# A change to a kernel

A Trainium2 kernel in raw Bass. Each change is traced through the code before it is run; then its result is given, and at the end why.

## The inputs

The reference program's inputs, by name, type and shape:

~~~text
L0_attn_x: float32 [4, 1024, 128]
L0_attn_time_decay: float32 [1, 1, 128]
L0_attn_time_first: float32 [1, 1, 128]
L0_attn_time_mix_k: float32 [1, 1, 128]
L0_attn_time_mix_v: float32 [1, 1, 128]
L0_attn_time_mix_r: float32 [1, 1, 128]
L0_attn_Wk: float32 [128, 128]
L0_attn_Wv: float32 [128, 128]
L0_attn_Wr: float32 [128, 128]
L0_attn_Wo: float32 [128, 128]
L0_ffn_w_gate: int32 [384, 128]
L0_ffn_w_up: int32 [384, 128]
L0_ffn_w_down: int32 [128, 384]
L1_attn_Wq: float32 [128, 128]
L1_attn_bq: float32 [128]
L1_attn_Wk: float32 [128, 128]
L1_attn_bk: float32 [128]
L1_attn_Wv: float32 [128, 128]
L1_attn_bv: float32 [128]
L1_attn_Wo: float32 [128, 128]
L1_attn_bo: float32 [128]
L1_ffn_ln_gamma: float32 [128]
L1_ffn_ln_beta: float32 [128]
L1_ffn_abel_w: float32 [128, 128]
L1_ffn_abel_b: float32 [128]
L1_ffn_moe_gate_w: float32 [128, 8]
L1_ffn_moe_gate_b: float32 [8]
L1_ffn_ew1: float32 [8, 128, 256]
L1_ffn_eb1: float32 [8, 256]
L1_ffn_ew2: float32 [8, 256, 128]
L1_ffn_eb2: float32 [8, 128]
L1_ffn_gens: float32 [3, 128, 128]
L1_ffn_gc_w: float32 [256, 1]
L1_ffn_gc_b: float32 [1]
~~~

## The kernel

This version passes the check below. Parts that the changes do not touch are left out, as marked.

~~~python
from contextlib import ExitStack
import concourse.bass as bass
from concourse import mybir
ALU = mybir.AluOpType
ACT = mybir.ActivationFunctionType
F32 = mybir.dt.float32
F16 = mybir.dt.float16
BF16 = mybir.dt.bfloat16
I32 = mybir.dt.int32
U32 = mybir.dt.uint32
AX = mybir.AxisListType
RMAX = bass.bass_isa.ReduceOp.max
P = 128
TILES = 4
# ... lines 15 to 17 left out
QSCALE = 1.0 / 127.0
WS = 64.0
# ... lines 20 to 27 left out
    before = [v for v in range(u) if MM1_BANK[v] == MM1_BANK[u]]
# ... lines 29 to 31 left out
def after(eng, sem, count):
    if isinstance(count, int) and count <= 0:
        return
    eng.wait_ge(sem, count)
# ... lines 36 to 39 left out
class Chain:
    def __init__(self, eng, sem, per_chunk=0):
        self.eng, self.sem, self.per_chunk = eng, sem, per_chunk
# ... lines 43 to 45 left out
    def link(self, instruction, wait=None):
        instruction.then_inc(self.sem, 1)
        self.n += 1
        if wait:
            wait(self.eng, self.sem, self.base + self.n)
        else:
            self.eng.wait_ge(self.sem, self.base + self.n)
    def close(self):
        assert self.n == self.per_chunk, (self.n, self.per_chunk)
def pipeline(eng, first, chunks, step, led=False):
    if not led:
        step(first - 1, 1, True, False, False)
    step(first, 0, True, True, False)
    with eng.Fori(0, (chunks - 2) // 2) as m:
        step(2 * m + (first + 1), 1, True, True, True)
# ... lines 61 to 66 stand in the diff
    step(first, 0, True, True, True, False)
    with eng.Fori(0, (chunks - 4) // 2) as m:
        step(2 * m + (first + 1), 1, True, True, True, True)
        step(2 * m + (first + 2), 0, True, True, True, True)
    step(first + chunks - 3, 1, True, True, True, True)
    step(first + chunks - 2, 0, False, True, True, True)
    step(first + chunks - 1, 1, False, False, True, True)
    step(first + chunks, 0, False, False, False, True)
class Arena:
    def __init__(self, whole):
        self.whole, self.used = whole, 0
    def take(self, dims, dt=F32, parts=P):
# ... lines 79 to 82 left out
        view = self.whole[0:parts, self.used:self.used + words]
        self.used += words
        assert self.used <= self.whole.shape[1], self.used
# ... lines 86 to 92 left out
def macaron_kernel(nc, ins, out):
    B, T, C = ins["L0_attn_x"].shape
    TOK = B * T
    NCH = TOK // CH
    NT = TOK // P
    HB = ins["L0_ffn_w_gate"].shape[0] // P
    E, _, EH = ins["L1_ffn_ew1"].shape
    EB = EH // P
    NU = E * EB
# ... lines 102 to 104 left out
    with ctx:
# ... lines 106 to 108 left out
        def sem(name):
            return ctx.enter_context(nc.semaphore(name))
        psum = ctx.enter_context(nc.psum_tensor("bank", [P, 8 * CH], F32))
        bank = [psum[:, i * CH:(i + 1) * CH] for i in range(8)]
        X = sb("X", [P, NT * P])
# ... lines 114 to 116 left out
        spare = sb("spare", [P, 4])
# ... lines 118 to 123 left out
        rstd = sb("rstd", [P, NT])
# ... lines 125 to 127 left out
        rr = sb("rr", [P, NT])
        nbias2 = sb("nbias2", [P, NT])
        keep = sb("keep", [P, NT])
        shift = sb("shift", [P, NT])
# ... lines 132 to 137 left out
        abhi = sb("abhi", [P, P], F16)
        ablo = sb("ablo", [P, P], F16)
# ... lines 140 to 142 left out
        abel_b = sb("abel_b", [P, 1])
# ... lines 144 to 154 left out
        gc12 = sb("gc12", [P, 1])
# ... lines 156 to 171 left out
        Z = sb("Z", [P, 2, CH])
# ... lines 173 to 175 left out
        f0.xhi = a.take([2, CH], F16)
        f0.xlo = a.take([2, CH], F16)
# ... lines 178 to 199 left out
        tm.r0 = a.take([CH])
        tm.t = a.take([CH])
# ... lines 202 to 207 stand in the diff
        sm.wa = a.take([4, P])
        sm.ew1 = a.take([NU, P])
        sm.ew2 = a.take([NU, P])
        sm.ab = a.take([P])
# ... lines 212 to 215 left out
        sm.rr = a.take([NROT, 2 * P])
# ... lines 217 to 219 left out
        sm.blkT = a.take([NU // TILES, CH])
        sm.bias = a.take([CH], parts=3)
# ... lines 222 to 225 left out
        mo = Buffers()
        mo.xn = a.take([CH])
        mo.xhi = a.take([2, CH], F16)
        mo.xlo = a.take([2, CH], F16)
        mo.wB = a.take([2, E, CH])
        mo.hw = a.take([4, CH])
        mo.hhi = a.take([8, CH], F16)
        mo.hlo = a.take([8, CH], F16)
        mo.ab = a.take([2, CH])
        mo.dm = a.take([CH])
        mo.g0 = a.take([2, CH])
        mo.gs = a.take([CH])
        mo.r = a.take([CH])
        mo.lgs = a.take([TILES, E])
        mo.top = a.take([TILES, E])
        mo.topi = a.take([TILES, E], U32)
        mo.topf = a.take([TILES, E])
        mo.dtop = a.take([TILES])
        mo.th = a.take([TILES])
        mo.eq = a.take([2, TILES, E])
# ... lines 246 to 251 stand in the diff
        fl.xT = a.take([CH])
        fl.qk = a.take([2, 2 * CH])
# ... lines 254 to 315 left out
        S0.bias = S0.pool
        S0.bias_rows = sem("setup_bias_rows")
        S0.place = sem("setup_place")
        LN = Semaphores()
        LN.var = sem("norm_var")
        LN.dve = sem("norm_dve")
        LN.pool = sem("norm_pool")
        LN.rstd = sem("norm_rstd")
        LN.bn = sem("norm_bn")
        FF = Semaphores()
        FF.z = sem("ffn_z")
        FF.tr = sem("ffn_tr")
        FF.x = sem("ffn_x")
        FF.xhi = sem("ffn_xhi")
        FF.xlo = sem("ffn_xlo")
# ... lines 331 to 340 left out
        TM.tr = sem("mix_tr")
# ... lines 342 to 360 left out
        MO = Semaphores()
        MO.z = sem("moe_z")
        MO.tr = sem("moe_tr")
        MO.x = sem("moe_x")
        MO.own = sem("moe_own")
        MO.xhi = sem("moe_xhi")
        MO.xlo = sem("moe_xlo")
        MO.xn = sem("moe_xn")
        MO.logits = sem("moe_logits")
        MO.dtop = sem("moe_dtop")
        MO.th = sem("moe_th")
# ... lines 372 to 378 stand in the diff
        MO.gelu = sem("moe_gelu")
        MO.wd = sem("moe_wd")
        MO.wB = [sem(f"moe_wB{k}") for k in range(E // 2)]
        MO.hw = sem("moe_hw")
        MO.hhi = sem("moe_hhi")
        MO.hlo = sem("moe_hlo")
        MO.mm2 = sem("moe_mm2")
        MO.dm = sem("moe_dm")
        MO.gate = sem("moe_gate")
        MO.tg = sem("moe_tg")
        MO.zadd = sem("moe_zadd")
        MO.m = sem("moe_m")
        MO.g0 = sem("moe_g0")
        MO.gs = sem("moe_gs")
        MO.r = sem("moe_r")
        MO.rT = sem("moe_rT")
        FL = Semaphores()
        FL.z = sem("flow_z")
        FL.tr = sem("flow_tr")
# ... lines 398 to 441 left out
        CREDIT = 1
        def wait_apart(eng, sem, count, word=0):
            eng.wait_ge(sem, count)
            eng.memset(spare[:, word:word + 1], 0.0)
        def tile_of(c, t, number):
            return t * NCH + c if number in STRIDED else c * TILES + t
        def chunk_cols(view, chunks, number):
            if number in STRIDED:
                return view.rearrange("p (b n) -> p b n", b=TILES)[:, :, chunks]
            return view[:, chunks.start * TILES:chunks.stop * TILES]
        def stages(eng, ffn0, mixing, experts, flow, ahead):
            eng.wait_ge(S0.consts, N_CONST)
            eng.wait_ge(S0.x_first, 16)
            eng.wait_ge(S0.x_rest, 16 * (NCH - 1))
# ... lines 456 to 458 left out
            eng.wait_ge(FF.x, NCH + CREDIT)
            mixing(TM, 0, 2)
            ahead(FF, NCH, 3)
            eng.wait_ge(TM.x, NCH + CREDIT)
            ffn0(FF, NCH, 3)
            ahead(MO, 0, 4)
            eng.wait_ge(FF.x, 2 * NCH + CREDIT)
            eng.wait_ge(S0.flo, NU // TILES + 1)
# ... lines 467 to 473 stand in the diff
            experts(MO, NCH, 6)
        stored = ctx.enter_context(nc.semaphore("stored"))
        x_tiles = ins["L0_attn_x"].rearrange("b (t p) c -> p (b t) c", p=P)
        out_tiles = out.rearrange("b (t p) c -> p (b t) c", p=P)
        X3 = X[:, :].rearrange("p (t c) -> p t c", c=P)
        wrows = nc.dram_tensor("wrows", [2, E, CH], F32).ap()
        out_parts = out.rearrange("b (n p) c -> p b n c", p=P)
        X4 = X[:, :].rearrange("p (b n c) -> p b n c", b=TILES, c=P)
        block = ctx.enter_context(nc.Block())
        @block.sync
        def _(sp):
            sp.dma_start(sm.G, ins["L1_ffn_gens"].rearrange("r p c -> p r c")).then_inc(S0.w_gens, 16)
            for k, name in enumerate(("gate", "up")):
                sp.dma_start(sm.wi[:, k, :].rearrange("p (j d) -> p j d", d=P),
                             ins[f"L0_ffn_w_{name}"].rearrange("(j p) d -> p j d", p=P)).then_inc(S0.w_ffn0, 16)
            sp.dma_start(sm.wi[:, 2, :], ins["L0_ffn_w_down"]).then_inc(S0.w_ffn0, 16)
            sp.dma_start(X3[:, 0:TILES, :], x_tiles[:, 0:TILES, :]).then_inc(S0.x_first, 16)
            for k, name in enumerate(("Wk", "Wv", "Wr", "Wo")):
                sp.dma_start(sm.wa[:, k, :], ins[f"L0_attn_{name}"]).then_inc(S0.w_attn0, 16)
# ... lines 493 to 499 left out
            for half in (slice(0, NU // 2), slice(NU // 2, NU)):
                sp.dma_start(sm.ew2[:, half, :], ew2_rows[:, half, :]).then_inc(S0.w_ew2, 16)
# ... lines 502 to 515 left out
            for dst, src in moe_loads:
                sp.dma_start(dst, src).then_inc(S0.w_moe, 16)
            for k, name in enumerate(("Wq", "Wk", "Wv", "Wo")):
                sp.dma_start(fw[:, k, :], ins[f"L1_attn_{name}"]).then_inc(S0.w_flow, 16)
            for k, name in enumerate(("bq", "bk", "bv", "bo")):
                for r in range(3):
                    sp.dma_start(sm.bias[r:r + 1, k * P:(k + 1) * P],
                                 ins[f"L1_attn_{name}"].rearrange("(o c) -> o c", o=1)).then_inc(S0.w_flow, 16)
            def routes(c):
                sp.wait_ge(MO.wT, c + 1)
                for k in range(E // 2):
                    after(sp, MO.wB[k], 16 * c)
                sp.dma_start(wrows[c % 2], mo.wT[0:E, c % 2, :]).then_inc(MO.wd, 16)
                sp.wait_ge(MO.wd, 16 * (c + 1))
                after(sp, MO.hw, NU * (c - 1))
                for k in range(E // 2):
                    sp.dma_start(mo.wB[:, c % 2, 2 * k:2 * k + 2, :],
                                 wrows[c % 2, 2 * k:2 * k + 2, :].partition_broadcast(P)).then_inc(MO.wB[k], 16)
            for c in range(NCH):
                routes(c)
            routes(NCH)
# ... lines 537 to 543 stand in the diff
        def _(pool):
            def setup():
                pool.memset(ident[:, :], 0.0).then_inc(S0.pool, 1)
# ... lines 547 to 605 left out
            def rstd_part(S, number, n):
                def link(instruction):
                    norm_chain.link(instruction)
                chunks = (slice(0, 1), slice(1, NCH - 1), slice(NCH - 1, NCH))[n]
# ... lines 610 to 614 left out
                if S is MO:
                    link(pool.tensor_tensor(part(r2), part(rstd), part(rstd), ALU.mult))
# ... lines 617 to 619 left out
                    link(pool.tensor_tensor(part(rr), part(rstd), part(v2), ALU.mult))
                    link(pool.tensor_tensor(part(nbias2), part(nmean), part(rr), ALU.mult))
                    link(pool.tensor_scalar(part(keep), part(rstd), 0.5, 1.0, ALU.mult, ALU.add))
                    link(pool.tensor_scalar(part(shift), part(nbias), 0.5, None, ALU.mult))
                pool.memset(pool_spare[:, :], 0.0).then_inc(LN.rstd, 1)
# ... lines 625 to 631 left out
            def ahead(S, first, number):
                for n in range(1 if number == 1 else 0, 3):
                    pool.wait_ge(LN.var, 2 * number - (n < 2))
# ... lines 635 to 640 stand in the diff
                        for j in range(HB):
                            u = HB * p + j
                            pool.wait_ge(S.hhi, HB * i + j + 1)
                            pool.tensor_tensor(f0.hlo[:, u, :], f0.h[:, u % 2, :], f0.hhi[:, u, :],
                                               ALU.subtract).then_inc(S.hlo, 1)
                        if number == FOLD.stage and not lag:
                            low_fold((0, 1))
                        if number == FOLD.stage and not lead:
                            low_fold((2, 3))
                pipeline(pool, first, NCH, step, led=number == 1)
            def mixing(S, first, number):
                pool.wait_ge(S.init, 1)
                def step(i, p, far, lead, mid, lag):
                    o = p * CH
                    if mid:
                        e1 = tm.ex[:, 4 * p + 2, :]
                        pool.wait_ge(S.ex, 2 * i + 2)
                        pool.wait_ge(S.scans, 2 * i + 1)
                        pool.tensor_tensor(tm.n2, e1, tm.SB[:, o:o + CH], ALU.mult).then_inc(S.n12, 1)
                        pool.wait_ge(S.scans, 2 * i + 2)
                        pool.tensor_tensor(tm.n1, e1, tm.SA[:, o:o + CH], ALU.mult).then_inc(S.n12, 1)
                        pool.wait_ge(S.n12, 2 * i + 2)
                        pool.wait_ge(S.e2v, i + 1)
                        pool.tensor_tensor(tm.num, tm.n1, tm.e2v, ALU.add).then_inc(S.num, 1)
                        pool.wait_ge(S.num, 3 * i + 1)
                        pool.wait_ge(S.sr, i + 1)
                        pool.tensor_tensor(tm.ns, tm.num, tm.sr[:, p, :], ALU.mult).then_inc(S.num, 1)
                        pool.wait_ge(S.num, 3 * i + 2)
                        pool.wait_ge(S.dex, 2 * i + 2)
# ... lines 670 to 676 stand in the diff
                        pool.tensor_tensor(mo.hlo[:, u % 8, :], mo.hw[:, u % 4, :], mo.hhi[:, u % 8, :],
                                           ALU.subtract).then_inc(S.hlo, 1)
                    for u in range(NU):
                        if mid:
                            low(u)
                pipeline(pool, first, NCH, step)
            def flow(S, first, number):
                pool.wait_ge(S0.bias_rows, CH // (2 * P) + 2 * TILES)
# ... lines 685 to 723 left out
        def _(act):
            A = act.activation
            def setup():
                act.wait_ge(S0.gtp, 1)
                A(sm.GT.rearrange("p a b -> p (a b)"), bank[6][:, 0:NROT * P], ACT.Copy).then_inc(S0.gt, 1)
                for k in range(3):
                    act.wait_ge(S0.trf, k + 1)
                    A(f0hi[:, k, :], bank[k][:, 0:HB * P], ACT.Copy).then_inc(S0.f0hi, 1)
# ... lines 732 to 740 left out
                for r in range(NROT):
                    act.wait_ge(S0.gtp, r + 2)
                    A(sm.rr[:, r, P:2 * P], bank[5 + r][:, P:2 * P], ACT.Copy).then_inc(S0.gt, 1)
                act.wait_ge(FF.tr, 1)
                A(f0.xhi[:, 0, :], bank[0][:, :], ACT.Copy).then_inc(FF.xhi, 1)
                act.wait_ge(S0.w_moe, 16 * N_MOE)
                act.wait_ge(S0.folds, 1)
                A(ew1hi[:, :, :], sm.ew1, ACT.Identity, scale=gamma_s[:, 0:1]).then_inc(S0.e1hi, 1)
                A(abhi[:, :], sm.ab, ACT.Identity, scale=gamma_s[:, 0:1]).then_inc(S0.e1hi, 1)
            def fold_a():
                act.wait_ge(S0.small, 1)
                A(sm.eb2T, bank[FOLD.m][:, 0:E], ACT.Copy).then_inc(S0.eb2T, 1)
                for g in range(NU // TILES):
                    act.wait_ge(S0.ft, g + 1)
                    A(sm.blkT[:, g, :], bank[FOLD.turn[g]][:, :], ACT.Copy).then_inc(S0.fT, 1)
                    if g == 0:
                        act.wait_ge(S0.mtp, 1)
                        A(sm.MT, bank[FOLD.m][:, 0:P], ACT.Copy).then_inc(S0.mt, 1)
                    if g == 1:
                        act.wait_ge(S0.mtp, 2)
                        A(sm.R, bank[FOLD.m][:, 0:P], ACT.Copy).then_inc(S0.mt, 1)
            def fold_b():
                for g in range(NU // TILES):
# ... lines 764 to 766 left out
                    A(sm.blkT[:, g, :], bank[FOLD.out[g % 2]][:, :], ACT.Copy, scale=WS).then_inc(S0.fhi, 1)
                act.wait_ge(S0.fm, NU // TILES + 1)
                act.wait_ge(S0.consts, N_CONST)
                A(ebw[0:E, :], bank[FOLD.small][0:E, P:2 * P], ACT.Copy, scale=WS).then_inc(S0.fhi, 1)
            def normalise(c, zp, sem, first, number, tiles=range(TILES)):
                scale, bias = (rr, nbias2) if number in (4, 6) else (rstd, nbias)
                if tiles[0] == 0 and isinstance(c, int) and c < first + 2:
                    early = 0 if c > first else 1 if number == 5 else 2
                    act.wait_ge(LN.rstd, 3 * number - early)
                for t in tiles:
                    tile = tile_of(c - first, t, number)
                    last = A(Z[:, zp, t * P:(t + 1) * P], X[:, bass.ds(tile * P, P)], ACT.Identity,
                             bias=bias[:, bass.ds(tile, 1)], scale=scale[:, bass.ds(tile, 1)])
                if tiles[-1] == TILES - 1:
                    last.then_inc(sem, 1)
# ... lines 782 to 784 left out
            def ffn0(S, first, number):
                def step(i, p, lead, mid, lag):
                    def low(j):
                        act.wait_ge(S.h, HB * i + j + 1)
                        A(f0.hhi[:, HB * p + j, :], f0.h[:, (HB * p + j) % 2, :], ACT.Copy).then_inc(S.hhi, 1)
                    for j in range(HB):
                        if lead and mid and j == HB - 1:
                            act.wait_ge(S.tr, i + 2)
                            A(f0.xhi[:, 1 - p, :], bank[0][:, :], ACT.Copy).then_inc(S.xhi, 1)
                        if mid:
                            act.wait_ge(S.gu, HB * i + j + 1)
                            A(f0.sg[:, (HB * p + j) % 2, :], bank[1 + (HB * p + j) % 2][:, :], ACT.Silu,
                              scale=QSCALE).then_inc(S.sg, 1)
                        if lead and mid and j == 0:
                            normalise(i + 1, 1 - p, S.z, first, number)
                        if mid and j:
                            low(j - 1)
                        if lag and j == 1:
                            act.wait_ge(S.down_mm, i)
                            A(f0.y, bank[5][:, :], ACT.Copy).then_inc(S.y, 1)
                        if lead and not mid and j == HB - 1:
                            act.wait_ge(S.tr, i + 2)
                            A(f0.xhi[:, 1 - p, :], bank[0][:, :], ACT.Copy).then_inc(S.xhi, 1)
                    if mid:
                        low(HB - 1)
                pipeline(act, first, NCH, step, led=number == 1)
            def mixing(S, first, number):
                def step(i, p, far, lead, mid, lag):
                    n = 1 - p
                    def decays(m):
                        act.wait_ge(S.d, 2 * (i + 1) + m + 1)
                        for k, sign in enumerate((-1.0, 1.0) if m == 0 else (1.0, -1.0)):
                            A(tm.rl[:, 2 * m + k, :], tm.d[:, m, :], ACT.Relu, scale=sign).then_inc(S.rl, 1)
# ... lines 818 to 820 left out
                        A(tm.ex[:, 4 * n + 2 * m:4 * n + 2 * m + 2, :], tm.rl[:, 2 * m:2 * m + 2, :], ACT.Exp,
                          scale=-1.0).then_inc(S.ex, 1)
# ... lines 823 to 827 left out
                    if far:
                        act.wait_ge(S.tr, i + 3)
                        after(act, S.kv, 3 * (i + 2))
                        o = 1 + p * CH
                        A(tm.XN[:, o:o + CH], bank[0][:, :], ACT.Copy).then_inc(S.xn, 1)
# ... lines 833 to 836 left out
                    if mid:
# ... lines 838 to 840 left out
                        A(tm.r0, tm.lnd, ACT.Exp, scale=-1.0).then_inc(S.dex, 1)
                    if mid and not lead:
                        fold_b()
                    if lead:
                        if lag:
                            act.wait_ge(S.num, 3 * i - 1)
                        act.wait_ge(S.kv, 3 * (i + 1) + 2)
# ... lines 848 to 854 stand in the diff
                        A(mo.hhi[:, u % 8, :], mo.hw[:, u % 4, :], ACT.Copy).then_inc(S.hhi, 1)
                    for u in range(NU):
                        if mid:
                            act.wait_ge(S.mm1, NU * i + u + 1)
                            A(bank[MM1_BANK[u]][:, :], bank[MM1_BANK[u]][:, :], ACT.Gelu, scale=1.0 / WS,
# ... lines 860 to 886 stand in the diff
                    after(act, S.out, c)
                    A(fl.oT, bank[4], ACT.Copy).then_inc(S.oT, 1)
                for i in range(-1, NCH + 1):
# ... lines 890 to 893 left out
                    if a < NCH:
                        act.wait_ge(S.tr, a + 1)
                        after(act, S.vp, a)
                        A(fl.xT, bank[1], ACT.Copy).then_inc(S.xT, 1)
                    if now:
                        act.wait_ge(S.pr2, b + 1)
                        A(fl.cum2, psum[:, 3 * CH:5 * CH], ACT.Copy).then_inc(S.snap2, 1)
                        act.preload_act_table_set("natural_log_exp_and_others")
                        act.wait_ge(S.con, b + 1)
                        A(fl.cs, fl.con[:, TILES * HEADS:2 * TILES * HEADS], ACT.Exp, scale=place_inv[:, b:b + 1])\
# ... lines 904 to 915 left out
                    if a < NCH:
# ... lines 917 to 919 left out
                        A(fl.v[:, a % 3, :], bank[0], ACT.Copy).then_inc(S.v, 1)
                    if now:
                        act.wait_ge(S.rc, b + 1)
                        A(fl.cum3, bank[3][:, 0:TILES * HEADS], ACT.Copy).then_inc(S.snap3, 1)
                    if a + 1 < NCH:
                        normalise(a + 1, (a + 1) % 2, S.z, first, number)
                    if a < NCH:
                        act.wait_ge(S.pr, a + 1)
                        A(fl.cum1, psum[:, CH:3 * CH], ACT.Copy).then_inc(S.snap1, 1)
                    if now:
                        act.wait_ge(S.qqTp, b + 1)
                        after(act, S.oTp, b - 1)
                        A(fl.qqT[:, b % 2, :], bank[3], ACT.Copy).then_inc(S.qqT, 1)
# ... lines 933 to 936 left out
        def _(dve):
            TS, TT, STT = dve.tensor_scalar, dve.tensor_tensor, dve.scalar_tensor_tensor
            flat = "p a b -> p (a b)"
            halves = "p (a b) -> p a b"
            def setup():
                dve.wait_ge(S0.w_gens, 16)
                TS(sm.G, sm.G, 0.5 ** SQUARINGS, None, ALU.mult).then_inc(S0.g, 1)
# ... lines 944 to 950 left out
                TS(rest[:, :], tvec[:, 2:5], -1.0, 1.0, ALU.mult, ALU.add).then_inc(S0.rest, 1)
# ... lines 952 to 954 left out
                for n, k in enumerate(range(TAYLOR - 1, 0, -1)):
                    for r in range(NROT):
# ... lines 957 to 960 left out
                        else:
                            dve.tensor_copy(sm.rr[:, r, 0:P], bank[5 + r][:, 0:P]).then_inc(S0.rot, 1)
# ... lines 963 to 972 left out
                for i in range(SQUARINGS):
# ... lines 974 to 981 left out
                    if i == SQUARINGS - 3:
                        dve.wait_ge(S0.w_moe, 16 * N_MOE)
                        TS(gamma_s[:, :], gamma[:, :], WS, None, ALU.mult).then_inc(S0.folds, 1)
# ... lines 985 to 987 left out
                dve.wait_ge(FF.xhi, 1)
                TT(f0.xlo[:, 0, :], bank[0][:, :], f0.xhi[:, 0, :], ALU.subtract).then_inc(FF.xlo, 1)
# ... lines 990 to 1017 left out
            def variances(number, last):
                chunks = slice(NCH - 1, NCH) if last else slice(1 if number == 1 else 0, NCH - 1)
                dve.wait_ge(LN.bn, NCH * number - 1 - (not last))
                variance_of(chunks, number if number == 6 else 0, LN.var)
            def variance_of(chunks, number, sem):
# ... lines 1023 to 1026 left out
                TT(m, col(1), col(4), ALU.subtract).then_inc(LN.dve, 1)
                TT(v, col(2), col(5), ALU.add).then_inc(LN.dve, 1)
                norm_chain.n += 2
                link(STT(out=nm, in0=col(1), scalar=-1.0, in1=col(4), op0=ALU.mult, op1=ALU.subtract))
                TS(nm, nm, 0.5, None, ALU.mult).then_inc(LN.dve, 1)
# ... lines 1032 to 1043 left out
            def finish_x(c, first, in0, scalar, sem, count):
                add_to_x(c, first, in0, scalar, sem)
                wait_apart(dve, sem, count)
                tile_stats(c - first)
            def ffn0(S, first, number):
                if first == 0:
                    dve.memset(spare[:, 1:2], 0.0).then_inc(S.x, CREDIT)
                def step(i, p, lead, mid, lag):
                    if lag and not mid:
                        variances(number + 1, False)
                    if mid:
                        for j in range(HB):
                            if lead and j == HB - 1:
                                dve.wait_ge(S.xhi, i + 2)
                                TT(f0.xlo[:, 1 - p, :], bank[0][:, :], f0.xhi[:, 1 - p, :], ALU.subtract)\
                                    .then_inc(S.xlo, 1)
                            u = (HB * p + j) % 2
                            dve.wait_ge(S.sg, HB * i + j + 1)
                            after(dve, S.hlo, HB * i + j - 1)
                            STT(out=f0.h[:, u, :], in0=bank[3 + u][:, :], scalar=QSCALE, in1=f0.sg[:, u, :],
                                op0=ALU.mult, op1=ALU.mult).then_inc(S.h, 1)
                    if mid and not lag and number == FOLD.stage:
                        fold_a()
                    if lead and not mid:
                        dve.wait_ge(S.xhi, i + 2)
                        TT(f0.xlo[:, 1 - p, :], bank[0][:, :], f0.xhi[:, 1 - p, :], ALU.subtract)\
                            .then_inc(S.xlo, 1)
                    if lag:
                        dve.wait_ge(S.down, i)
                        finish_x(i - 1, first, bank[7][:, :], 0.5 * QSCALE, S.x, i + CREDIT)
                pipeline(dve, first, NCH, step, led=number == 1)
            def mixing(S, first, number):
# ... lines 1076 to 1081 left out
                dve.memset(spare[:, 1:2], 0.0).then_inc(S.x, CREDIT)
                def step(i, p, far, lead, mid, lag):
# ... lines 1084 to 1121 left out
                    if lag:
                        dve.wait_ge(S.out, i)
                        finish_x(i - 1, first, bank[7][:, :], -1.0, S.x, i + CREDIT)
# ... lines 1125 to 1131 stand in the diff
                    n = 1 - p
# ... lines 1133 to 1138 stand in the diff
                            dve.wait_ge(S.gelu, NU * i + u + 1)
                            if u % (2 * EB) == 0:
                                dve.wait_ge(S.wB[u // (2 * EB)], 16 * i + 16)
# ... lines 1142 to 1164 stand in the diff
                                op1=ALU.mult).then_inc(S.m, 1)
# ... lines 1166 to 1172 stand in the diff
                                        gate_b4[:, :, :], ALU.add), wait_apart)
                            for t in range(TILES):
# ... lines 1175 to 1177 left out
                               ALU.subtract).then_inc(S.dtop, 1)
                            for t in range(TILES):
# ... lines 1180 to 1191 stand in the diff
                            own.close()
                            TT(mo.wd, mo.wd, mo.sum, ALU.add).then_inc(S.wpair, 1)
                        if lag and u == 13:
# ... lines 1195 to 1204 stand in the diff
                pipeline(dve, first, NCH, step)
            def flow(S, first, number):
                G = TILES * HEADS
                def turn(c, b):
# ... lines 1209 to 1219 left out
                    dve.tensor_reduce(fl.o1[:, c % 2, b * P:(b + 1) * P],
                                      fl.prod[:, b % 2, :].rearrange("p (x d) -> p x d", d=HD), AX.X, ALU.add)\
# ... lines 1222 to 1233 left out
                for i in range(-1, NCH + 1):
# ... lines 1235 to 1266 left out
                    if a < NCH:
# ... lines 1268 to 1274 left out
                        TS(fl.rn, fl.r1, place[:, a:a + 1], None, ALU.mult).then_inc(S.rn, 1)
# ... lines 1276 to 1281 left out
        def _(pe):
            mm, tr = pe.matmul, pe.transpose
            def three(dst, whi, wlo, xhi, xlo, start=True, stop=True):
                mm(dst, whi, xhi, start=start, stop=False, skip_group_check=True)
                mm(dst, whi, xlo, start=False, stop=False, skip_group_check=True)
                return mm(dst, wlo, xhi, start=False, stop=stop, skip_group_check=True)
            def setup():
# ... lines 1289 to 1308 left out
                for r in range(NROT):
                    pe.wait_ge(S0.rot, NROT * (TAYLOR - 1) + r + 1)
                    tr(bank[5 + r][:, P:2 * P], rot(r), ident[:, :]).then_inc(S0.gtp, 1)
# ... lines 1312 to 1361 left out
            def ffn0(S, first, number):
                def step(i, p, lead, mid, lag):
                    for j in range(HB):
                        if mid:
                            if j == 0:
                                pe.wait_ge(S.xlo, i + 1)
                            b = (HB * p + j) % 2
                            after(pe, S.h, HB * i + j - 1)
                            cols = slice(j * P, (j + 1) * P)
                            for k, dst in ((0, bank[1 + b]), (1, bank[3 + b])):
                                last = three(dst[:, :], f0hi[:, k, cols], f0lo[:, k, cols], f0.xhi[:, p, :],
                                             f0.xlo[:, p, :])
                            last.then_inc(S.gu, 1)
                        if lag and j == 1:
                            pe.wait_ge(S.hlo, HB * i)
                            for m in range(HB):
                                u = HB * (1 - p) + m
                                w = slice(m * P, (m + 1) * P)
                                last = three(bank[5][:, :], f0hi[:, 2, w], f0lo[:, 2, w], f0.hhi[:, u, :],
                                             f0.hlo[:, u, :], start=(m == 0), stop=(m == HB - 1))
                            last.then_inc(S.down_mm, 1)
                        if lead and j == 1:
                            turn_chunk(Z, 1 - p, S.z, i + 2, S.tr)
                    if lag:
                        pe.wait_ge(S.y, i)
                        after(pe, S.x, i - 1 + CREDIT)
                        for t in range(TILES):
                            tok = slice(t * P, (t + 1) * P)
                            last = tr(bank[7][:, tok], f0.y[:, tok], ident[:, :])
                        last.then_inc(S.down, 1)
# ... lines 1392 to 1394 left out
                def step(i, p, far, lead, mid, lag):
                    if mid and not lead:
                        pe.wait_ge(S.xn, NCH)
                        pe.wait_ge(S.d, 2 * NCH)
                        pe.wait_ge(S.sr, NCH)
                        pe.wait_ge(S.e2v, NCH - 1)
                        fold_a()
                    if far:
                        turn_chunk(Z, p, S.z, i + 3, S.tr)
                    if lag:
                        pe.wait_ge(S.y, i)
                        after(pe, S.x, i - 1 + CREDIT)
                        for t in range(TILES):
                            tok = slice(t * P, (t + 1) * P)
                            last = mm(bank[7][:, tok], tm.y[:, 1 - p, tok], woT[:, :], start=True, stop=True)
                        last.then_inc(S.out, 1)
                    if mid and not lead:
                        fold_b()
                    if far:
                        o = p * CH
                        pe.wait_ge(S.xn, i + 3)
                        for m in (0, 2, 1):
                            if mid and m == 0:
                                pe.wait_ge(S.d, 2 * (i + 1))
                            if mid and m == 2:
                                pe.wait_ge(S.sr, i + 1)
                            if mid and m == 1:
                                pe.wait_ge(S.e2v, i + 1)
                            to = bank[1 + 3 * p + m][:, :]
                            mm(to, wnow[:, m, :], tm.XN[:, o + 1:o + 1 + CH], start=True, stop=False)
                            mm(to, wlast[:, m, :], tm.XN[:, o:o + CH], start=False, stop=True).then_inc(S.kv, 1)
                deep_pipeline(pe, first, NCH, step)
            def experts(S, first, number):
                TAIL = {0: (10,), 1: (11, 12), 2: (13, 14), 3: (15,)}
                def step(i, p, lead, mid, lag):
                    n = 1 - p
                    def second(c, cp, u):
                        pe.wait_ge(S.hlo, NU * c + u + 1)
                        if u == 0:
                            after(pe, S.dm, c)
                            mm(bank[5][:, :], ebw[:, :], mo.wT[:, cp, :], start=True, stop=False,
                               skip_group_check=True)
                        three(bank[5][:, :], ew2hi[:, u, :], ew2lo[:, u, :], mo.hhi[:, u % 8, :],
                              mo.hlo[:, u % 8, :], start=False, stop=(u == NU - 1)).then_inc(S.mm2, 1)
                    for u in range(NU):
                        if mid:
                            if u == 0:
                                pe.wait_ge(S.xlo, i + 1)
                            after(pe, S.hw, NU * i + bank_free(u))
                            three(bank[MM1_BANK[u]][:, :], ew1hi[:, u, :], ew1lo[:, u, :], mo.xhi[:, p, :],
                                  mo.xlo[:, p, :]).then_inc(S.mm1, 1)
                        for v in TAIL.get(u, ()) if lag else ():
# ... lines 1447 to 1462 stand in the diff
                            last.then_inc(S.logits, 1)
                        if lag and u == 12:
                            pe.wait_ge(S.r, i)
                            for t in range(TILES):
# ... lines 1467 to 1482 stand in the diff
                pe.wait_ge(S0.bias_rows, CH // (2 * P) + 2 * TILES)
                pe.wait_ge(S.init, 2)
# ... lines 1485 to 1610 left out
~~~

## The check

Each version is built for the chip and then run in the instruction-level simulator with its race detector on. The run must end, and the outputs must be finite and agree with the reference within bounds. A version can fail by a data race, a semaphore race, a deadlock, NaN or inf, wrong values, a read of memory that it has not written, or a refusal by the build. The simulator fills memory that was never written with NaN and refuses most reads of bytes that still belong to an earlier tile.

## Change 1, to the kernel above

~~~diff
--- before.py
+++ after.py
@@ -61,6 +61,16 @@
         step(2 * m + (first + 2), 0, True, True, True)
     step(first + chunks - 1, 1, False, True, True)
     step(first + chunks, 0, False, False, True)
+def onward_pipeline(eng, first, chunks, step):
+    step(first - 1, 1, True, False, False, True)
+    step(first, 0, True, True, False, True)
+    with eng.Fori(0, (chunks - 4) // 2) as m:
+        step(2 * m + (first + 1), 1, True, True, True, True)
+        step(2 * m + (first + 2), 0, True, True, True, True)
+    step(first + chunks - 3, 1, True, True, True, True)
+    step(first + chunks - 2, 0, True, True, True, False)
+    step(first + chunks - 1, 1, False, True, True, False)
+    step(first + chunks, 0, False, False, True, False)
 def deep_pipeline(eng, first, chunks, step):
     step(first - 2, 0, True, False, False, False)
     step(first - 1, 1, True, True, False, False)
@@ -202,6 +212,7 @@
         tm.y0 = a.take([CH])
         tm.sr = a.take([2, CH])
         tm.y = a.take([2, CH])
+        TM_WORDS = a.used
         sm = Buffers()
         sm.wi = a.take([3, HB * P], I32)
         sm.wf = a.take([3, HB * P])
@@ -246,6 +257,7 @@
         mo.sum = a.take([TILES, E])
         mo.diff = a.take([TILES, E])
         mo.wd = a.take([TILES, E])
+        a.used = max(a.used, TM_WORDS)
         mo.wT = a.take([2, CH])
         a = Arena(arena)
         fl = Buffers()
@@ -372,7 +384,6 @@
         MO.wpair = sem("moe_wpair")
         MO.wpT = sem("moe_wpT")
         MO.wT = sem("moe_wT")
-        MO.zero = sem("moe_zero")
         MO.abel_mm = sem("moe_abel_mm")
         MO.abel = sem("moe_abel")
         MO.mm1 = sem("moe_mm1")
@@ -467,7 +478,7 @@
             eng.wait_ge(S0.fhi, NU // TILES + 1)
             experts(MO, 0, 4)
             ahead(FL, 0, 5)
-            eng.wait_ge(MO.x, NCH)
+            eng.wait_ge(MO.x, NCH + CREDIT)
             flow(FL, 0, 5)
             ahead(MO, NCH, 6)
             eng.wait_ge(FL.x, NCH)
@@ -537,7 +548,7 @@
             for c in range(NCH):
                 if c + 1 < NCH:
                     routes(NCH + c + 1)
-                sp.wait_ge(MO.x, c + (NCH + 1))
+                sp.wait_ge(MO.x, c + (NCH + 1 + CREDIT))
                 sp.dma_start(out_parts[:, :, c:c + 1, :], X4[:, :, c:c + 1, :]).then_inc(stored, 16)
             sp.wait_ge(stored, 16 * NCH)
         @block.gpsimd
@@ -635,6 +646,7 @@
                     rstd_part(S, number, n)
                 if number == 2:
                     bias_parts()
+                    pool.memset(mo.wT, 0.0)
             def ffn0(S, first, number):
                 def step(i, p, lead, mid, lag):
                     if mid:
@@ -670,7 +682,6 @@
                         pool.tensor_tensor(tm.y0, tm.ns, tm.r0, ALU.mult).then_inc(S.num, 1)
                 deep_pipeline(pool, first, NCH, step)
             def experts(S, first, number):
-                pool.memset(mo.wT, 0.0).then_inc(S.zero, 1)
                 def step(i, p, lead, mid, lag):
                     def low(u):
                         pool.wait_ge(S.hhi, NU * i + u + 1)
@@ -848,7 +859,7 @@
                         A(tm.sr[:, n, :], bank[3 + 3 * n][:, :], ACT.Sigmoid).then_inc(S.sr, 1)
                 deep_pipeline(act, first, NCH, step)
             def experts(S, first, number):
-                def step(i, p, lead, mid, lag):
+                def step(i, p, lead, mid, lag, onward):
                     def high(c, u):
                         act.wait_ge(S.hw, NU * c + u + 1)
                         after(act, S.mm2, NU * c + u - 7)
@@ -860,27 +871,28 @@
                               bias=eb1[:, u:u + 1]).then_inc(S.gelu, 1)
                             if u:
                                 high(i, u - 1)
-                        if lead and mid and u < TILES // 2:
-                            normalise(i + 1, 1 - p, S.z, first, number, [2 * u, 2 * u + 1])
-                        if lead and u == 4:
+                        if lead and u == 2:
                             act.wait_ge(S.tr, i + 2)
                             A(mo.xn, bank[6][:, :], ACT.Copy).then_inc(S.xn, 1)
                             A(mo.xhi[:, 1 - p, :], bank[6][:, :], ACT.Copy).then_inc(S.xhi, 1)
+                        if onward and u in (10, 11, 12, 15):
+                            normalise(i + 2, p, S.z, first, number, [(10, 11, 12, 15).index(u)])
                         if lag and u == 9:
                             act.wait_ge(S.gate, i)
                             A(bank[6][:, :], bank[6][:, :], ACT.Tanh, scale=0.5, bias=gcbh[:, :]).then_inc(S.tg, 1)
-                        if lead and u == 7:
+                        if lead and u == 6:
                             act.wait_ge(S.dtop, i + 2)
                             A(mo.th, mo.dtop, ACT.Tanh, scale=0.5).then_inc(S.th, 1)
-                        if lead and u == NU - 1:
-                            act.wait_ge(S.abel_mm, i + 2)
-                            A(mo.ab[:, 1 - p, :], bank[6][:, :], ACT.Gelu, scale=1.0 / WS, bias=abel_b[:, :])\
+                        if mid and u == 13:
+                            act.wait_ge(S.abel_mm, i + 1)
+                            A(mo.ab[:, p, :], bank[7][:, :], ACT.Gelu, scale=1.0 / WS, bias=abel_b[:, :])\
                                 .then_inc(S.abel, 1)
-                            act.wait_ge(S.abel, i + 2)
-                            A(mo.g0[:, 1 - p, :], mo.ab[:, 1 - p, :], ACT.Copy, scale=gc12[:, :]).then_inc(S.g0, 1)
+                        if mid and u == 14:
+                            act.wait_ge(S.abel, i + 1)
+                            A(mo.g0[:, p, :], mo.ab[:, p, :], ACT.Copy, scale=gc12[:, :]).then_inc(S.g0, 1)
                     if mid:
                         high(i, NU - 1)
-                pipeline(act, first, NCH, step)
+                onward_pipeline(act, first, NCH, step)
             def flow(S, first, number):
                 def turned_output(c):
                     act.wait_ge(S.oTp, c + 1)
@@ -1125,7 +1137,9 @@
                 deep_pipeline(dve, first, NCH, step)
             def experts(S, first, number):
                 own = Chain(dve, S.own, 9)
-                dve.wait_ge(S.zero, 1 if first == 0 else 2)
+                if first == 0:
+                    dve.memset(spare[:, 1:2], 0.0).then_inc(S.x, CREDIT)
+                ZADD = (8, 11, 12, 14)
                 def step(i, p, lead, mid, lag):
                     if lag and not mid and number < 6:
                         variances(number + 1, False)
@@ -1133,6 +1147,7 @@
                     for u in range(NU):
                         if lag and u == 3:
                             dve.wait_ge(S.mm2, NU * i)
+                            dve.wait_ge(S.abel, i)
                             STT(out=mo.dm, in0=bank[5][:, :], scalar=0.5 / WS, in1=mo.ab[:, n, :],
                                 op0=ALU.mult, op1=ALU.subtract).then_inc(S.dm, 1)
                         if mid:
@@ -1142,23 +1157,24 @@
                             after(dve, S.hlo, NU * i + u - 3)
                             TT(mo.hw[:, u % 4, :], bank[MM1_BANK[u]][:, :], mo.wB[:, p, u // EB, :], ALU.mult)\
                                 .then_inc(S.hw, 1)
-                        if lag and u == 4:
+                        if lag and u == 5:
                             dve.wait_ge(S.dm, i)
                             dve.wait_ge(S.g0, i)
                             STT(out=mo.gs, in0=mo.dm, scalar=gcw[:, 1:2], in1=mo.g0[:, n, :], op0=ALU.mult,
                                 op1=ALU.add).then_inc(S.gs, 1)
-                        if lead and u == 4:
+                        if lead and u == 3:
                             dve.wait_ge(S.xhi, i + 2)
                             TT(mo.xlo[:, n, :], bank[6][:, :], mo.xhi[:, n, :], ALU.subtract).then_inc(S.xlo, 1)
-                        if lead and u == 12:
-                            dve.wait_ge(S.z, i + 2)
-                            if isinstance(i, int) and i < first + 1:
-                                dve.wait_ge(LN.rstd, 3 * number - (2 if i + 1 == first else 0))
-                            for t in range(TILES):
-                                k = tile_of(i + 1 - first, t, number)
-                                tile, c = X[:, bass.ds(k * P, P)], bass.ds(k, 1)
-                                last = TS(tile, tile, keep[:, c], shift[:, c], ALU.mult, ALU.add)
-                            last.then_inc(S.zadd, 1)
+                        if lead and u in ZADD:
+                            if u == ZADD[0]:
+                                dve.wait_ge(S.z, i + 2)
+                                if isinstance(i, int) and i < first + 1:
+                                    dve.wait_ge(LN.rstd, 3 * number - (2 if i + 1 == first else 0))
+                            k = tile_of(i + 1 - first, ZADD.index(u), number)
+                            tile, c = X[:, bass.ds(k * P, P)], bass.ds(k, 1)
+                            last = TS(tile, tile, keep[:, c], shift[:, c], ALU.mult, ALU.add)
+                            if u == ZADD[-1]:
+                                last.then_inc(S.zadd, 1)
                         if lag and u == 10:
                             dve.wait_ge(S.tg, i)
                             STT(out=bank[6][:, :], in0=bank[6][:, :], scalar=1.0, in1=mo.dm, op0=ALU.add,
@@ -1166,7 +1182,7 @@
                             dve.wait_ge(S.m, i)
                             STT(out=mo.r, in0=bank[6][:, :], scalar=0.5, in1=mo.ab[:, n, :], op0=ALU.mult,
                                 op1=ALU.add).then_inc(S.r, 1)
-                        if lead and u == 5:
+                        if lead and u == 4:
                             own.at(i + 1)
                             dve.wait_ge(S.logits, i + 2)
                             own.link(TT(mo.lgs, bank[7][:, 0:TILES * E].rearrange("p (t e) -> p t e", e=E),
@@ -1180,12 +1196,13 @@
                                 last = dve.max_index(mo.topi[:, t, :], mo.top[:, t, :], mo.lgs[:, t, :])
                             own.link(last)
                             own.link(dve.tensor_copy(mo.topf, mo.topi))
+                        if lead and u == 6:
                             for m in range(2):
                                 own.link(TT(mo.eq[:, m, :, :], iota8[:, :, :],
                                             mo.topf[:, :, m:m + 1].to_broadcast([P, TILES, E]), ALU.is_equal))
                             own.link(TT(mo.sum, mo.eq[:, 0, :, :], mo.eq[:, 1, :, :], ALU.add))
                             own.link(TT(mo.diff, mo.eq[:, 0, :, :], mo.eq[:, 1, :, :], ALU.subtract))
-                        if lead and u == 8:
+                        if lead and u == 7:
                             dve.wait_ge(S.th, i + 2)
                             share = mo.th.rearrange("p (t o) -> p t o", o=1).to_broadcast([P, TILES, E])
                             own.link(TT(mo.wd, mo.diff, share, ALU.mult))
@@ -1195,10 +1212,10 @@
                             dve.wait_ge(S.rT, i)
                             dve.wait_ge(S.zadd, i)
                             if first == 0:
-                                finish_x(i - 1, first, bank[6][:, :], 0.5, S.x, i)
+                                finish_x(i - 1, first, bank[6][:, :], 0.5, S.x, i + CREDIT)
                             else:
                                 add_to_x(i - 1, first, bank[6][:, :], 0.5, S.x, number)
-                        if lead and u == 11:
+                        if lead and u == 9:
                             dve.wait_ge(S.wpT, i + 2)
                             after(dve, S.wd, 16 * i)
                             dve.tensor_copy(mo.wT[0:E, n, :], bank[7][0:E, :]).then_inc(S.wT, 1)
@@ -1447,16 +1464,17 @@
                             second(i - 1, n, v)
                         if mid and u >= SKEW:
                             second(i, p, u - SKEW)
-                        if lead and u == 3:
-                            after(pe, S.abel, i + 1)
+                        if lead and u == 1:
+                            after(pe, S.x, i)
                             turn_chunk(Z, n, S.z, i + 2, S.tr, 6)
                         if lag and u == 8:
                             pe.wait_ge(S.gs, i)
                             if lead:
                                 pe.wait_ge(S.xlo, i + 2)
                             mm(bank[6][:, :], ones128[:, :], mo.gs, start=True, stop=True).then_inc(S.gate, 1)
-                        if lead and u == 5:
+                        if lead and u == 3:
                             pe.wait_ge(S.xn, i + 2)
+                            after(pe, S.abel, i)
                             for t in range(TILES):
                                 last = mm(bank[7][:, t * E:(t + 1) * E], mo.xn[:, t * P:(t + 1) * P], gate_g[:, :],
                                           start=True, stop=True)
@@ -1467,16 +1485,15 @@
                                 tok = slice(t * P, (t + 1) * P)
                                 last = tr(bank[6][:, tok], mo.r[:, tok], ident[:, :])
                             last.then_inc(S.rT, 1)
-                        if lead and u == 10:
+                        if lead and u == 9:
                             pe.wait_ge(S.wpair, i + 2)
                             for t in range(TILES):
                                 last = tr(bank[7][0:E, t * P:(t + 1) * P], mo.wd[:, t, :], ident[:, :])
                             last.then_inc(S.wpT, 1)
-                        if lead and u == NU - 1:
-                            if lag:
-                                pe.wait_ge(S.x, i)
-                            pe.wait_ge(S.xlo, i + 2)
-                            three(bank[6][:, :], abhi[:, :], ablo[:, :], mo.xhi[:, n, :], mo.xlo[:, n, :])\
+                        if mid and u == 11:
+                            if lead:
+                                pe.wait_ge(S.wT, i + 2)
+                            three(bank[7][:, :], abhi[:, :], ablo[:, :], mo.xhi[:, p, :], mo.xlo[:, p, :])\
                                 .then_inc(S.abel_mm, 1)
                 pipeline(pe, first, NCH, step)
             def flow(S, first, number):
~~~

### Trace

**Step 1. Inventory, in diff order.**
- `onward_pipeline`: a new ACT schedule with an `onward` flag.
- `TM_WORDS`, `a.used = max(...)`: `mo.wT` starts no lower than the end of the mixing buffers.
- `MO.zero` removed, with the DVE wait on it.
- `MO.x` gains `CREDIT` in the flow gate and the stores.
- Pool: the `mo.wT` memset moves from `experts` to `ahead` at `number == 2`.
- ACT `experts`: xn/xhi at u=2, th at u=6. Chunk i+2 is normalised in four slots. abel is read from bank 7 for chunk i at u=13, g0 at u=14.
- DVE: credit memset, wait on `S.abel`, gs u=5, xlo u=3, logits u=4, eq u=6, wd u=7, zadd in slots 8/11/12/14, wT copy u=9.
- PE: turn u=1 with `after(S.x, i)`, logits u=3 with `after(S.abel, i)`, wpT u=9, abel u=11 into bank 7 for chunk i.

**Step 2. Onward schedule.** The steps are first-1, first, the loop first+1 .. first+NCH-4, then NCH-3, NCH-2, NCH-1, NCH. Parity holds: an odd offset gets p=1. Onward is true up to NCH-3, so chunks 1 .. NCH-1 are normalised, as `pipeline` did. Chunk 0 was never normalised inside the steps (`lead and mid`). The LN wait for c=first+1 sits at tile 0 and still executes, because `tiles[0] == 0`.

**Step 3. Z slots.** Does chunk i+2 overwrite Z[p] too soon? Z[p] held chunk i, transposed in step i-1. ACT waits `S.tr, i + 2` at u=2 of step i, a later PE transpose, and TensorE completes in program order. This holds.

**Step 4. The S.x credit.** The DVE adds 1 once, when `first == 0`. After chunk i-1, the count is i+1, matching `finish_x(..., i + CREDIT)`. The flow gate is NCH+1 and the stores wait c+NCH+2, so both agree.
PE `after(pe, S.x, i)` at u=1 protects bank 6 from the read for chunk i-2. That chunk's increment brings the count to i. For i=1 the credit alone meets it, and chunk -1 has no read. In the second pass, i=NCH+1 wants NCH+1, already present.

**Step 5. Bank 6 within a step.** Turn, then ACT xn and xhi, then DVE xlo (waits xhi), then the gate matmul at u=8, which waits `S.xlo, i + 2`. PE also took `S.xn` at u=3. At i=NCH-1 there is no lead, so the gate waits only `S.gs, i`. gs is issued on the in-order DVE after the previous read of bank 6, and for first == 0 `wait_apart` adds an explicit wait on that read.

**Step 6. X updates.** zadd for chunk i+1 waits `S.z, i + 2`, the last normalise tile of that chunk. `finish_x` at u=13 of step i waits `S.zadd, i`, completed in step i-2. No conflict appears.

**Step 7. abel over abel in bank 7.** At i=NCH-1 PE skips `S.wT`. Is the ACT read of chunk NCH-2's abel finished? At u=8 PE waited `S.gs, i`. gs waits `S.g0, i`, and ACT issues g0 only after `act.wait_ge(S.abel, i + 1)` one step earlier. Explicitly chained.

**Step 8. Bank 7: wT copy against the next logits, middle trip.** In step i-1 the DVE runs `dve.tensor_copy(mo.wT[0:E, n, :], bank[7][0:E, :])` at u=9. In the same step, at u=11, PE waits `S.wT` under `if mid` and `if lead`. Then logits of step i at u=3 are safe from the copy, and `after(pe, S.abel, i)` covers the ACT read.

**Step 9. The same pair on the first trip.** Step first-1 has lead true and mid false. PE emits the wpT transposes at u=9; `if mid and u == 11` is false, so the `S.wT` wait is absent. With i=0 at step first, the PE waits before logits are:
- u=0: `S.xlo` ≥ 1, DVE u=3 of step -1, before the copy.
- u=1: `S.z` ≥ 2 in `turn_chunk`; ACT produces it in step -1 at u=15, after waiting `S.tr`, `S.dtop` and `LN.rstd`. None depends on the wT copy. `after(S.x, 0)` is skipped.
- u=3: `S.xn` ≥ 2, ACT after `S.tr`; `after(S.abel, 0)` is skipped.
- `after(pe, S.hw, NU * i + bank_free(u))` for u=0..3.

**Step 10. Can the hw wait close it?** The table `MM1_BANK` is left out. Bank 5 holds the second product, 6 the gate, 7 the router, leaving banks 0 to 4. If all five rotate, the first reuse within a chunk is u=5, waiting for hw ≥ 1. For u=0..3 the count is at most 0 when i=0 and is skipped. Only a rotation of three banks or fewer would order this at u=3.
`second` does not help: TAIL runs units 10..15, so SKEW is 6 and its first `S.hlo` wait is at u=6. The old logits at u=5 came after mm1 unit 5, whose hw ≥ 1 wait covers the copy: hw unit 0 waits wB, which SP loads after `sp.wait_ge(MO.wT, c + 1)`. Moving to u=3 drops that protection.

**Step 11. Overlap.** Logits write bank 7 columns 0..31 (4 × 8) on all partitions. The copy reads partitions 0..7, all 512 columns. The bytes overlap, and the PSUM page of the Trainium skill calls a TensorE write beside a VectorE read in one bank and quadrant a collision. The second pass repeats it: i=NCH gives `S.abel` ≥ NCH, already met.

**Step 12. Remaining places.** The wT memset carries no increment; the `max` with `TM_WORDS` guarantees that wT lies above the mixing buffers, while the f0 and sm placements are partly unseen. The pool continues through later norm parts that signal `LN.rstd`. Whether wT fits cannot be summed. No wait cycle shows: PE u=11 needs wT from DVE u=9, which needs wpT from PE u=9 and hw units whose mm1 is already issued. ACT's u=13 wait needs only PE u=11.

**Step 13. Weighing.** The unordered pair in steps 9 to 11 is present on every run under a five-bank rotation: DVE reading chunk 0's transposed weights from bank 7 while PE may write chunk 1's logits. The race detector is expected to stop there. The remaining doubt is the unseen bank table.

Verdict before the run: it fails with a data race (chance of passing: 22 in 100).

### Result

The version passed the check. It also gave the right result on a Trainium2 chip.

## Why change 1 passed

A near version failed with a semaphore race:

~~~text
SemaphoreRace: Pool (I-762) increments semaphore 179:moe_z from 1 to 2 and is not ordered after PE (I-7852)'s wait for it >= 1, which can be met by Activation (I-2579) (incremented it to 1) and also by this update: on hardware the wait may pass after either.
~~~

From that version to this one (the hunks that bear on the fault; 5 others are left out):

~~~diff
--- before.py
+++ after.py
@@ -62,4 +62,14 @@
     step(first + chunks - 1, 1, False, True, True)
     step(first + chunks, 0, False, False, True)
+def onward_pipeline(eng, first, chunks, step):
+    step(first - 1, 1, True, False, False, True)
+    step(first, 0, True, True, False, True)
+    with eng.Fori(0, (chunks - 4) // 2) as m:
+        step(2 * m + (first + 1), 1, True, True, True, True)
+        step(2 * m + (first + 2), 0, True, True, True, True)
+    step(first + chunks - 3, 1, True, True, True, True)
+    step(first + chunks - 2, 0, True, True, True, False)
+    step(first + chunks - 1, 1, False, True, True, False)
+    step(first + chunks, 0, False, False, True, False)
 def deep_pipeline(eng, first, chunks, step):
     step(first - 2, 0, True, False, False, False)
@@ -679,14 +689,4 @@
                                            ALU.subtract).then_inc(S.hlo, 1)
                     for u in range(NU):
-                        if lead and mid and u == 0:
-                            after(pool, S.tr, i)
-                            if isinstance(i, int) and i == first:
-                                pool.wait_ge(LN.rstd, 3 * number)
-                            for t in range(TILES):
-                                tile = tile_of(i + 1 - first, t, number)
-                                last = pool.tensor_scalar(Z[:, 1 - p, t * P:(t + 1) * P], X[:, bass.ds(tile * P, P)],
-                                                          rr[:, bass.ds(tile, 1)], nbias2[:, bass.ds(tile, 1)],
-                                                          ALU.mult, ALU.add)
-                            last.then_inc(S.z, 1)
                         if mid:
                             low(u)
@@ -860,5 +860,5 @@
                 deep_pipeline(act, first, NCH, step)
             def experts(S, first, number):
-                def step(i, p, lead, mid, lag):
+                def step(i, p, lead, mid, lag, onward):
                     def high(c, u):
                         act.wait_ge(S.hw, NU * c + u + 1)
@@ -872,12 +872,14 @@
                             if u:
                                 high(i, u - 1)
-                        if lead and u == 3:
+                        if lead and u == 2:
                             act.wait_ge(S.tr, i + 2)
                             A(mo.xn, bank[6][:, :], ACT.Copy).then_inc(S.xn, 1)
                             A(mo.xhi[:, 1 - p, :], bank[6][:, :], ACT.Copy).then_inc(S.xhi, 1)
+                        if onward and u in (10, 11, 12, 15):
+                            normalise(i + 2, p, S.z, first, number, [(10, 11, 12, 15).index(u)])
                         if lag and u == 9:
                             act.wait_ge(S.gate, i)
                             A(bank[6][:, :], bank[6][:, :], ACT.Tanh, scale=0.5, bias=gcbh[:, :]).then_inc(S.tg, 1)
-                        if lead and u == 7:
+                        if lead and u == 6:
                             act.wait_ge(S.dtop, i + 2)
                             A(mo.th, mo.dtop, ACT.Tanh, scale=0.5).then_inc(S.th, 1)
@@ -891,5 +893,5 @@
                     if mid:
                         high(i, NU - 1)
-                pipeline(act, first, NCH, step)
+                onward_pipeline(act, first, NCH, step)
             def flow(S, first, number):
                 def turned_output(c):
@@ -1214,5 +1216,5 @@
                             else:
                                 add_to_x(i - 1, first, bank[6][:, :], 0.5, S.x, number)
-                        if lead and u == 11:
+                        if lead and u == 9:
                             dve.wait_ge(S.wpT, i + 2)
                             after(dve, S.wd, 16 * i)
@@ -1463,5 +1465,5 @@
                         if mid and u >= SKEW:
                             second(i, p, u - SKEW)
-                        if lead and u == 2:
+                        if lead and u == 1:
                             after(pe, S.x, i)
                             turn_chunk(Z, n, S.z, i + 2, S.tr, 6)
@@ -1471,5 +1473,5 @@
                                 pe.wait_ge(S.xlo, i + 2)
                             mm(bank[6][:, :], ones128[:, :], mo.gs, start=True, stop=True).then_inc(S.gate, 1)
-                        if lead and u == 4:
+                        if lead and u == 3:
                             pe.wait_ge(S.xn, i + 2)
                             after(pe, S.abel, i)
~~~

The place the trace suspected was bank 7 on the first trip. PE writes chunk 1's logits at `if lead and u == 3`, while the DVE reads the bank in `dve.tensor_copy(mo.wT[0:E, n, :], bank[7][0:E, :])` one step earlier. `pe.wait_ge(S.xn, i + 2)` orders them. In step first, ACT issues that `xn` at u=2, after `high(i, u - 1)` with u=2, which waits `S.hw` ≥ 2. Hw unit 0 waits `S.wB[...]`, which SP loads only after `sp.wait_ge(MO.wT, c + 1)`, the copy's own increment. The second pass has the same chain, offset by NCH.

The near version shows another risk. Its Pool block raised `S.z` for chunk 1. At i=0 `after(pool, S.tr, i)` returns at once, leaving there only `LN.rstd`, so nothing held Pool behind ACT's increment to 1 or behind PE's wait for `moe_z` ≥ 1 (likely the first `turn_chunk`, whose body is left out). The rule: an increment that can also meet a wait must be ordered after that wait or after the increments that the wait counted.

This version deletes the Pool block. ACT normalises chunk i+2 from u=10, after `act.wait_ge(S.tr, i + 2)` at u=2. For i=-1 that is `S.tr` ≥ 1, the transpose that follows PE's wait. The increment to 2 therefore comes after it. The version also gave the right result on a chip.

The trace in hindsight. Step 9 went wrong at "`S.xn` ≥ 2, ACT after `S.tr`". It took the wait printed next to the `xn` instruction as its only predecessor. The ACT loop puts `if mid:` with `high(i, u - 1)` before `if lead and u == 2`, so in step first ACT has already waited for hw 1 and 2 when it issues `xn`.

Step 10 then searched only PE's direct `S.hw` waits and `second`. Its claim that "Only a rotation of three banks or fewer would order this" is false: the order arrives through ACT whatever the bank table holds. Moving to u=3 does put the logits before mm1 unit 5's own hw wait, but it does not leave the copy unordered, as the step concludes. Step 10 itself wrote down the link from hw unit 0 through wB to `MO.wT`, and did not apply it to `xn`. The unordered pair of step 11 and the verdict of step 13 fall with it; the passing version does not have that fault. The byte overlap in step 11 is right.

Step 3 found the `S.tr` line but used it only for the Z slot, never for the order of the `S.z` increments.

To carry over. When an instruction moves to an earlier slot of a software pipeline, trace each semaphore it waits on back through everything the producing engine waited for before that increment, on the first trip too. When one semaphore's increments are split over two engines, check that each later increment is ordered after the earlier waits or after the increments that those waits counted, especially where `after` with count 0 vanishes.
